# A change to a kernel

A Trainium2 kernel in raw Bass. Each change is traced through the code before it is run; then its result is given, and at the end why.

## The inputs

The reference program's inputs, by name, type and shape:

~~~text
L0_attn_x: float32 [4, 1024, 128]
L0_attn_Wq: float32 [128, 128]
L0_attn_bq: float32 [128]
L0_attn_Wk: float32 [128, 128]
L0_attn_bk: float32 [128]
L0_attn_Wv: float32 [128, 128]
L0_attn_bv: float32 [128]
L0_attn_Wo: float32 [128, 128]
L0_attn_bo: float32 [128]
L0_ffn_centroids: float32 [8, 128]
L0_ffn_ln_g: float32 [8, 128]
L0_ffn_ln_b: float32 [8, 128]
L0_ffn_W1: float32 [8, 128, 512]
L0_ffn_b1: float32 [8, 512]
L0_ffn_W2: float32 [8, 512, 128]
L0_ffn_b2: float32 [8, 128]
L1_attn_Wq: float32 [128, 1024]
L1_attn_Wk: float32 [128, 1024]
L1_attn_Wv: float32 [128, 1024]
L1_attn_Wproj: float32 [1024, 128]
L1_attn_q_rms_w: float32 [64]
L1_attn_k_rms_w: float32 [64]
L1_attn_omega: float32 [16]
L1_attn_u: float32 [16, 64]
L1_ffn_w1_w: float32 [512, 128]
L1_ffn_w1_s: float32 [512]
L1_ffn_w2_w: float32 [512, 128]
L1_ffn_w2_s: float32 [512]
L1_ffn_h1_w: float32 [512, 512]
L1_ffn_h1_s: float32 [512]
L1_ffn_h2_w: float32 [512, 512]
L1_ffn_h2_s: float32 [512]
L1_ffn_w3_w: float32 [128, 512]
L1_ffn_w3_s: float32 [128]
~~~

## The kernel

This version passes the check below. Parts that the changes do not touch are left out, as marked.

~~~python
from contextlib import ExitStack
from itertools import chain
import numpy as np
import concourse.bass as bass
from concourse import mybir
from concourse.alu_op_type import AluOpType as ALU
ACT = mybir.ActivationFunctionType
AX = mybir.AxisListType
F32 = mybir.dt.float32
F32R = mybir.dt.float32r
BF16 = mybir.dt.bfloat16
P = 128
BANK = 512
CHUNK = 512
TILES = CHUNK // P
EPS = 1e-5
POS = 64
MAXROW = 68
MASKED = -1e30
LOWEST = -3e38
class Lane:
    def __init__(self, nc, engine, name, per):
        self.sem, self.engine, self.per, self.base, self.n = nc.alloc_semaphore(name), engine, per, per, 0
# ... lines 24 to 34 left out
def settle(*lanes):
    found, said = [x.n for x in lanes], [x.per for x in lanes]
# ... lines 37 to 39 left out
    for n, _ in enumerate(main):
# ... lines 41 to 45 left out
    for _ in side:
        pass
def barrier(nc):
    nc.all_engine_barrier()
def sbuf(nc, ctx, name, shape, dt=F32):
    return ctx.enter_context(nc.sbuf_tensor(name, shape, dt))
def attention(nc, ps, const, tag, qh, ql, kh, kl, extra, v_of, y_of, groups, heads, seq):
    NB = 4
    W = seq
    IT = seq // P
    HC = seq // BANK
    two = ql is not None and heads == 2
    wide = P // heads
    R = 4 * heads if heads > 2 else 12
    units = [(c, j) for c in range(HC) for j in range((c + 1) * BANK // P)]
    U = len(units) * heads
    assert U % R == 0 and HC == 2 and groups % NB == 0
    RING = 3
    rows = [(t, j0) for t in range(IT) for j0 in range(0, (t + 1) * P, BANK)]
    CH = len(rows) * heads
    assert CH % RING == 0 and U % RING == 0
    n_load = len(qh) + len(kh) + 1 + len(extra) + (len(ql) + len(kl) if two else 0)
    with ExitStack() as ctx:
        QA = [sbuf(nc, ctx, f"{tag}QA{b}", [P, heads, W], F32R) for b in range(NB)]
        KA = [sbuf(nc, ctx, f"{tag}KA{b}", [P, heads, W], F32R) for b in range(NB)]
        QB = [sbuf(nc, ctx, f"{tag}QB{b}", [P, heads, W], F32R) for b in range(NB)] if two else None
        KB = [sbuf(nc, ctx, f"{tag}KB{b}", [P, heads, W], F32R) for b in range(NB)] if two else None
        V = [sbuf(nc, ctx, f"{tag}V{b}", [P, IT, P]) for b in range(NB)]
        prob = sbuf(nc, ctx, f"{tag}prob", [P, R, BANK])
        mx = sbuf(nc, ctx, f"{tag}mx", [P, 2, heads, IT])
        mx2 = sbuf(nc, ctx, f"{tag}mx2", [P, 2, heads, IT // 2])
        negT = sbuf(nc, ctx, f"{tag}negT", [heads * IT, NB, P], F32R)
        spare = sbuf(nc, ctx, f"{tag}spare", [P, RING])
        if two:
            sums = sbuf(nc, ctx, f"{tag}sums", [P, HC, heads, BANK])
        else:
            den = sbuf(nc, ctx, f"{tag}den", [P, BANK])
        rec = sbuf(nc, ctx, f"{tag}rec", [P, TILES * heads])
# ... lines 84 to 88 left out
        O = ps[:, 6, :]
# ... lines 90 to 101 left out
        summed = nc.alloc_semaphore(f"{tag}_summed")
# ... lines 103 to 108 left out
        stored = [nc.alloc_semaphore(f"{tag}_stored{c}") for c in range(HC)]
# ... lines 110 to 121 left out
        def load(g, b, first=True, second=True):
            parts = []
            if first:
                parts += [(QA, r, s) for r, s in qh] + [(KA, r, s) for r, s in kh]
                if two:
                    parts += [(QB, r, s) for r, s in ql] + [(KB, r, s) for r, s in kl]
            if second:
                parts += [(KA if k else QA, r, s) for k, r, s in extra]
            for buf, (r0, r1), src in parts:
                nc.sync.dma_start(buf[b][r0:r1, :, :].bitcast(F32), src(g)).then_inc(ld[b], 16)
            if first:
                nc.sync.dma_start(V[b][:, :, :], v_of(g)).then_inc(ld[b], 16)
        def loaded(engine, r, b):
            engine.wait_ge(ld[b], (r + 1) * 16 * n_load)
        def maxima(g, r, b, h, t, j0):
# ... lines 137 to 143 left out
            j1 = min((t + 1) * P, j0 + BANK)
            s = S1[k % RING]
            diag = j1 == (t + 1) * P
            nc.tensor.matmul(s[:, 0:j1 - j0], QA[b][:, h, t * P:(t + 1) * P], KA[b][:, h, j0:j1], start=True, stop=True).then_inc(s1_full, 1)
            nc.vector.wait_ge(s1_full, n + 1)
            if diag:
                nc.vector.memset(spare[:, k % RING:k % RING + 1], 0.0)
                nc.vector.tensor_tensor_reduce(s[:, 0:j1 - j0], s[:, 0:j1 - j0], const["mask_ij"][:, BANK - (j1 - j0):BANK],
                                               1.0, LOWEST, ALU.add, ALU.max, mx[:, b % 2, h, t:t + 1]).then_inc(s1_free, 1)
            else:
                to = mx2[:, b % 2, h, t - IT // 2:t - IT // 2 + 1]
                nc.vector.tensor_reduce(to, s[:, 0:j1 - j0], axis=AX.X, op=ALU.max).then_inc(s1_free, 1)
        def turn_maxima(g, b, ahead):
            nc.vector.wait_ge(s1_free, (g + 1) * CH + RING)
            upper = mx[:, b % 2, :, IT // 2:IT]
            nc.vector.tensor_tensor(upper, upper, mx2[:, b % 2, :, :], ALU.max).then_inc(mx_done, 1)
            nc.tensor.wait_ge(mx_done, g + 1)
            if ahead:
                nc.tensor.wait_ge(s1_free, (g + 1) * CH + RING + 1)
            nc.tensor.transpose(S1[0][0:heads * IT, 0:P], mx[:, b % 2, :, :].rearrange("p h t -> p (h t)"), const["ident"][:, :]).then_inc(t_full, 1)
            nc.vector.wait_ge(t_full, g + 1)
            nc.vector.tensor_scalar(negT[:, b, :], S1[0][0:heads * IT, 0:P], -1.0, None, ALU.mult).then_inc(neg_full, 1)
            nc.sync.wait_ge(neg_full, g + 2)
            nc.sync.dma_start(QA[b][MAXROW:MAXROW + 1, :, :].bitcast(F32), negT[:, b, :].bitcast(F32)).then_inc(row_full[b], 16)
# ... lines 168 to 170 left out
        def exponentials(g, r, b, u, h):
            c, j = units[u]
            k = u * heads + h
            n = g * U + k
            if k == 0:
                nc.tensor.wait_ge(row_full[b], (r + 1) * 16)
            off = max(0, j * P - c * BANK)
            i0, i1 = c * BANK + off, (c + 1) * BANK
            s = S2[k % RING][:, off:BANK]
            diag = j * P >= c * BANK
            nc.tensor.wait_ge(p_full, n + 1)
            added = diag and not two
            last = nc.tensor.matmul(s, KA[b][:, h, j * P:(j + 1) * P], QA[b][:, h, i0:i1], start=True, stop=not (two or added))
            if two:
                last = nc.tensor.matmul(s, KB[b][:, h, j * P:(j + 1) * P], QB[b][:, h, i0:i1], start=False, stop=True)
            if added:
                last = nc.tensor.matmul(S2[k % RING][:, off:off + P], const["identb"][:, :], const["mask_ji_add"][:, :],
                                        start=False, stop=True)
            last.then_inc(s2_full, 1)
            if diag and not added:
                nc.vector.wait_ge(s2_full, n + 1)
                tile = s[:, 0:P]
                nc.vector.tensor_tensor(tile, tile, const["mask_ji"][:, :], ALU.min).then_inc(s2_masked, 1)
                nc.scalar.wait_ge(s2_masked, masks_before(g, u) + h + 1)
            else:
                nc.scalar.wait_ge(s2_full, n + 1)
            nc.scalar.wait_ge(p_free, n + 1)
            if two:
                nc.scalar.wait_ge(summed, n + 1)
            nc.scalar.activation(prob[:, k % R, off:BANK], s, ACT.Exp).then_inc(p_full, 1)
        def add_up(g, u, h):
            c, j = units[u]
            k = u * heads + h
            off = max(0, j * P - c * BANK)
            pool, total = nc.gpsimd, sums[:, c, h, :]
            if j == 0:
                if h == 0:
                    pool.wait_ge(d_turned, g * HC + c + 1)
                pool.wait_ge(p_full, g * U + k + 1 + RING)
                pool.tensor_tensor(total, prob[:, k % R, :], const["zero"][:, :], ALU.add).then_inc(summed, 1)
                return
            pool.wait_ge(p_full, g * U + k + 1 + RING)
            pool.wait_ge(summed, g * U + k + R - heads + 1)
            pool.tensor_tensor(total[:, off:BANK], total[:, off:BANK], prob[:, k % R, off:BANK], ALU.add).then_inc(summed, 1)
        def values(g, b, u):
            c, j = units[u]
            off = max(0, j * P - c * BANK)
            first, final = j == 0, u + 1 == len(units) or units[u + 1][0] != c
            if first:
                nc.tensor.wait_ge(o_done, g * HC + c + 1)
            nc.tensor.wait_ge(p_full, g * U + (u + 1) * heads + RING)
            for h in range(heads):
                k = u * heads + h
                last = nc.tensor.matmul(O[h * wide:(h + 1) * wide, off:BANK], V[b][:, j, h * wide:(h + 1) * wide],
                                        prob[:, k % R, off:BANK], start=first, stop=final)
            last.then_inc(p_free, heads)
        def copy_den(g, c):
            if two:
                return
            done = sum(1 for x in units if x[0] <= c) * heads
            nc.scalar.wait_ge(p_free, g * U + done + R)
            nc.scalar.activation(den[:, :], O, ACT.Copy).then_inc(d_copied, 1)
        def turn_den(g, c):
            if two:
                nc.tensor.wait_ge(summed, g * U + sum(1 for x in units if x[0] <= c) * heads + R)
# ... lines 236 to 239 left out
                        last = nc.tensor.matmul(D[:, n:n + 1], sums[:, c, h, t * P:(t + 1) * P], const["ones"][:, 0:1], start=True, stop=True)
# ... lines 241 to 243 left out
                    last = nc.tensor.matmul(D[:, t * heads:(t + 1) * heads], den[:, t * P:(t + 1) * P], const["pick"][:, 0:heads],
                                            start=True, stop=True)
            last.then_inc(d_turned, 1)
            nc.vector.wait_ge(d_turned, g * HC + c + 1 + DA)
            nc.vector.reciprocal(rec[:, :], D[:, 0:TILES * heads]).then_inc(r_full, 1)
            nc.vector.wait_ge(r_full, (g * HC + c) * 2 + 1)
            nc.vector.tensor_copy(recw[:, :, :], rec[:, :].unsqueeze(2).to_broadcast([P, TILES * heads, wide])).then_inc(r_full, 1)
        def spread(g, c):
# ... lines 252 to 254 left out
                last = nc.tensor.matmul(D[:, t * P:(t + 1) * P], lhs, const["ident"][:, :], start=True, stop=True)
            last.then_inc(rb_full, 1)
            nc.scalar.wait_ge(rb_full, g * HC + c + 1)
            nc.scalar.activation(recb[:, :], D, ACT.Copy).then_inc(rb_copied, 1)
        def normalise(g, c):
            nc.vector.wait_ge(rb_copied, g * HC + c + 1)
            nc.vector.wait_ge(stored[c], (g + 1) * 16)
            nc.vector.tensor_tensor(oT[:, c, :], O, recb[:, :], ALU.mult).then_inc(o_done, 1)
            nc.sync.wait_ge(o_done, g * HC + c + 2)
            nc.sync.dma_start(y_of(g, c), oT[:, c, :]).then_inc(stored[c], 16)
# ... lines 265 to 321 left out
        def step(g, r, b, r1, r2, more, most):
            b1, b2 = (b + 1) % NB, (b + 2) % NB
            ahead = Maxima(g + 2, r2, b2, most, more)
# ... lines 325 to 327 left out
        def load_when_free(g, b):
            nc.sync.wait_ge(p_free, (g - NB + 1) * U + R)
            load(g, b)
        for b in range(NB):
            n = n_zero = 0
            load(b, b, second=False)
            for buf, pos, engine, copy in ((QA, const["qpos"], nc.vector, nc.vector.tensor_copy), (KA, const["kpos"], nc.gpsimd, nc.scalar.copy)):
                for h in range(heads):
                    copy(buf[b][POS:P, h, :], pos[POS:P, :]).then_inc(setup[b], 1)
                    n += 1
                if not two:
                    engine.memset(buf[b][32:POS, :, :].bitcast(F32), 0.0).then_inc(setup[b], 1)
                    n += 1
                    for h in range(0, heads, 2):
                        nc.scalar.dma_start(buf[b][24:32, h:h + 2, :].bitcast(F32), const["zeros"].partition_broadcast(8)).then_inc(zeroed[b], 16)
                        n_zero += 16
            nc.sync.wait_ge(setup[b], n)
            if n_zero:
                nc.sync.wait_ge(zeroed[b], n_zero)
            load(b, b, first=False)
        nc.vector.sem_inc(neg_full, 1)
        Maxima(0, 0, 0, turn=False).give(1)
        ahead = Maxima(1, 0, 1)
        ahead.give(RING / CH)
        block(0, 0, 0, 0, None, ahead, RING / CH, 1)
        body = groups // NB
        with nc.Fori(0, body - 1) as it:
            nc.disable_value_cache = True
            for b in range(NB):
                g = it * NB + b
                step(g, it, b, it + (b + 1) // NB, it + (b + 2) // NB, True, True)
                load_when_free(g + NB, b)
        for b in range(NB):
            step((body - 1) * NB + b, body - 1, b, body - 1, body - 1, b < 3, b < 2)
        for n in range(lag + 2):
            for action, of_before, x in plan(0, n):
                if of_before:
                    do(action, groups - 1, NB - 1, 1, x)
# ... lines 366 to 371 stand in the diff
        V.did(nc.vector.bn_stats(stats[:, t, :], x[:, t, :]))
    V.need(nc.vector, V.n)
    nc.vector.memset(spare[:, 0:1], 0.0)
    for t in range(TILES):
        V.did(nc.vector.bn_aggr(mv[:, t, :], stats[:, t, :]))
    varied = V.n
    yield
    V.need(nc.scalar, varied)
    root = A.did(nc.scalar.activation(rstd[:, :], mv[:, :, 1], ACT.Sqrt, bias=eps[:, 0:1]))
    yield
    A.need(nc.vector, root)
    V.did(nc.vector.reciprocal(rstd[:, :], rstd[:, :]))
    V.need(nc.vector, V.n)
    for t in range(TILES):
        V.did(nc.vector.tensor_scalar(out[:, t, :], x[:, t, :], mv[:, t, 0:1], rstd[:, t:t + 1],
                                      ALU.subtract, ALU.mult))
    return V.n
def at_once(steps):
    while True:
        try:
            next(steps)
        except StopIteration as end:
            return end.value
def turn(nc, T, A, src, bank, dst, ident):
    for t in range(TILES):
        last = nc.tensor.transpose(bank[:, t * P:(t + 1) * P], src[:, t, :], ident)
# ... lines 398 to 400 left out
def project0(nc, ps, const, ins, scr, tokens, heads):
# ... lines 402 to 404 left out
    with ExitStack() as ctx:
# ... lines 406 to 414 left out
        sem = lambda n: nc.alloc_semaphore(f"p0_{n}")
        w_in, x_in, stored = sem("w_in"), [sem("x_in0"), sem("x_in1")], [sem("stored0"), sem("stored1")]
        turned = sem("turned")
        xT_full = sem("xT_full")
        product = sem("product")
        qk_full = sem("qk_full")
        high_full = sem("high_full")
        v_full = sem("v_full")
        low_full = sem("low_full")
        scaled = sem("scaled")
# ... lines 425 to 428 left out
        def load(c, r, p):
            nc.sync.wait_ge(turned, c + 1)
            nc.sync.dma_start(x[:, p, :, :], ins["x"][bass.ds(c * CHUNK, CHUNK), :].rearrange("(t p) d -> p t d", p=P)).then_inc(x_in[p], 16)
        def transpose(c, r, p):
            nc.tensor.wait_ge(x_in[p], r * 16 + 16)
            nc.tensor.wait_ge(xT_full, c + 1)
            for t in range(TILES):
                last = nc.tensor.transpose(ps[:, p, t * P:(t + 1) * P], x[:, p, t, :], const["ident"][:, :])
            last.then_inc(turned, 1)
            nc.scalar.wait_ge(turned, c + 3)
            nc.scalar.wait_ge(product, c * 6 + 6)
            nc.scalar.activation(xT[:, p, :], ps[:, p, :], ACT.Copy).then_inc(xT_full, 1)
        def project(c, r, p):
# ... lines 442 to 448 left out
            nc.scalar.wait_ge(stored[p], (r + 1) * 16 * STORES)
# ... lines 450 to 453 left out
            for n in range(2):
                nc.scalar.wait_ge(qk_full, c * 2 + n + 3)
                nc.scalar.activation(high[:, p, n, :], full[:, p, n, :], ACT.Copy).then_inc(high_full, 1)
            nc.vector.wait_ge(stored[p], (r + 1) * 16 * STORES)
            for t in range(TILES):
                nc.vector.wait_ge(product, c * 6 + t + 15)
                nc.vector.tensor_tensor(v[:, p, t, :], ps[:, 4 + t, :], bv[:, :], ALU.add).then_inc(v_full, 1)
# ... lines 461 to 463 left out
        def store(c, r, p):
            at = bass.ds(c * CHUNK, CHUNK)
            nc.sync.wait_ge(v_full, c * 4 + 8)
            nc.sync.wait_ge(low_full, c * 2 + 6)
            nc.sync.dma_start(scr["v0"][at, :].rearrange("(t p) n -> p t n", p=P), v[:, p, :, :]).then_inc(stored[p], 16)
            for n, name in enumerate(("q0", "k0")):
                nc.sync.dma_start(scr[name][0, :, at], high[:, p, n, :].bitcast(F32)).then_inc(stored[p], 16)
                nc.sync.dma_start(scr[name][1, :, at], low[:, p, n, :].bitcast(F32)).then_inc(stored[p], 16)
# ... lines 472 to 479 left out
        nc.vector.tensor_scalar(bq[:, :], bq[:, :], scale, None, ALU.mult).then_inc(scaled, 1)
# ... lines 481 to 493 left out
        for p in range(2):
            nc.sync.wait_ge(stored[p], 16 * STORES * (chunks // 2 + 1))
        barrier(nc)
def middle(nc, ps, const, ins, scr, tokens, experts, hidden, heads, dim):
# ... lines 498 to 500 left out
    HD = heads * dim
    PAIRS = HD // P
    with ExitStack() as ctx:
# ... lines 504 to 515 left out
        G = sbuf(nc, ctx, "mG", [P, heads])
        om, om1, slopes = (sbuf(nc, ctx, f"m{n}", [P, heads]) for n in ("om", "om1", "slopes"))
        iota = sbuf(nc, ctx, "miota", [P, TILES, experts])
        eps, spare = sbuf(nc, ctx, "meps", [P, 1]), sbuf(nc, ctx, "mspare", [P, 1])
# ... lines 520 to 538 left out
        sem = lambda n: nc.alloc_semaphore(f"m_{n}")
        w_first, w_expert, w_rest, c_in, j_in = sem("w_first"), sem("w_expert"), sem("w_rest"), sem("c_in"), sem("j_in")
        out_x, out_g, out_v, out_qk = sem("out_x"), sem("out_g"), sem("out_v"), sem("out_qk")
        s0, s1 = sem("setup_v"), sem("setup_a")
# ... lines 543 to 558 left out
        def prepare():
# ... lines 560 to 575 left out
            nc.sync.dma_start(scr["ku"], usq[:, :]).then_inc(w_rest, 16)
            nc.sync.wait_ge(w_rest, n_rest + 16)
            nc.sync.dma_start(sq[:, 0:HD], scr["ku"].rearrange("h d -> (h d)").partition_broadcast(P)).then_inc(w_rest, 16)
# ... lines 579 to 586 left out
            nc.scalar.activation(om1[:, :], om1[:, :], ACT.Exp, scale=-1.0).then_inc(s1, 1)
# ... lines 588 to 594 left out
        ident = const["ident"][:, :]
# ... lines 596 to 602 left out
        def load(c, T, V, A):
            at = bass.ds(c * CHUNK, CHUNK)
            for lane in (T, V, A):
                lane.need(nc.sync, lane.n)
            nc.sync.dma_start(y[:, :, :], scr["y0"][:, at].rearrange("(k p) n -> p k n", p=P)).then_inc(c_in, 16)
            nc.sync.dma_start(x[:, :, :], ins["x"][at, :].rearrange("(t p) d -> p t d", p=P)).then_inc(c_in, 16)
# ... lines 609 to 724 left out
        def after(c, T, V, A):
            at = bass.ds(c * CHUNK, CHUNK)
# ... lines 727 to 737 left out
            def multiply(k):
                t, kind = items[k]
# ... lines 740 to 742 left out
                bank = 3 + k % 2 * 2
# ... lines 744 to 759 left out
            def reduce(k):
                t, kind = items[k]
# ... lines 762 to 768 left out
            def scale(k):
                t, kind = items[k]
# ... lines 771 to 784 left out
            def transpose(k, half):
                t, kind = items[k]
                if kind == 2:
                    return
                V.need(nc.tensor, out_at[k][1])
                if evac:
                    V.need(nc.tensor, evac[-1])
                else:
                    A.need(nc.tensor, zc)
                for m in range(4):
                    b = half * 4 + m
                    last = nc.tensor.transpose(ps[:, 7, m * P:(m + 1) * P], qk[:, kind, b * P:(b + 1) * P], ident)
                turned[k] = T.did(last)
                if kind == 0 and half == 0:
                    nc.vector.wait_ge(out_qk, c * 64 * TILES + (t + 1) * 64)
                    nc.scalar.wait_ge(out_qk, c * 64 * TILES + (t + 1) * 64)
                T.need(nc.scalar, turned[k])
                wn = (wqn, wkn)[kind]
                view = ps[:, 7, :].rearrange("p (m i) -> p m i", i=P)
                to = slice(half * 4, half * 4 + 4)
                hi = A.did(nc.scalar.activation(high[:, kind, to, :], view, ACT.Copy, scale=wn[:, 0:1]))
                A.need(nc.vector, hi)
                evac.append(V.did(nc.vector.scalar_tensor_tensor(low[:, kind, to, :], view, wn[:, 0:1],
                                                                 high[:, kind, to, :].bitcast(F32), ALU.mult, ALU.subtract)))
                if kind == 1 and half == 1:
                    V.need(nc.sync, evac[-1])
                    for n, name in enumerate(("q1", "k1")):
                        for part, buf in enumerate((high, low)):
                            nc.sync.dma_start(scr[name][part, :, at][:, t * P:(t + 1) * P].rearrange("(k p) i -> p k i", p=P),
                                              buf[:, n, :, :].bitcast(F32)).then_inc(out_qk, 16)
# ... lines 815 to 833 left out
        def gates(c, T, V, A):
            at = bass.ds(c * CHUNK, CHUNK)
# ... lines 836 to 897 left out
        T, V, A = lanes("l", PER["T"], PER["V"], PER["A"])
# ... lines 899 to 910 left out
        for part in (ending, after, gates):
# ... lines 912 to 917 left out
def final(nc, ps, const, ins, scr, result, tokens, hidden, kc):
    PER = {"T": 19, "V": 36, "A": 15}
    FC = hidden // P
    with ExitStack() as ctx:
# ... lines 922 to 926 left out
        eps, spare = sbuf(nc, ctx, "feps", [P, 1]), sbuf(nc, ctx, "fspare", [P, 1])
# ... lines 928 to 932 left out
        wp_in, w_in, c_in, out, s0 = (nc.alloc_semaphore(f"f_{n}") for n in ("wp_in", "w_in", "c_in", "out", "s0"))
        weights = [(w1[:, :], ins["fw1"]), (w2[:, :], ins["fw2"]), (sc[:, :, :], ins["fsc"]), (h1[:, :, :], ins["fh1"]),
                   (h2[:, :, :], ins["fh2"]), (w3[:, :, :], ins["fw3"]), (s3[:, :], ins["fs3"].partition_broadcast(P))]
        nc.sync.dma_start(wp[:, :, :], ins["wproj"]).then_inc(wp_in, 16)
# ... lines 937 to 940 left out
        ident = const["ident"][:, :]
# ... lines 942 to 944 left out
        def load(c, T, V, A):
            at = bass.ds(c * CHUNK, CHUNK)
            for lane in (T, V, A):
                lane.need(nc.sync, lane.n)
            nc.sync.dma_start(y[:, :, :], scr["y1"][:, at].rearrange("(k p) n -> p k n", p=P)).then_inc(c_in, 16)
            nc.sync.dma_start(x[:, :, :], scr["x2"][at, :].rearrange("(t p) d -> p t d", p=P)).then_inc(c_in, 16)
        def before(c, T, V, A):
            V.need(nc.tensor, V.n)
            A.need(nc.tensor, A.n)
            nc.tensor.wait_ge(c_in, c * 32 + 32)
            nc.vector.wait_ge(c_in, c * 32 + 32)
# ... lines 956 to 970 left out
        def network(T, V, A):
            ring = []
            def bank():
# ... lines 974 to 1014 left out
        def after(c, T, V, A):
# ... lines 1016 to 1032 left out
            nc.sync.dma_start(result[bass.ds(c * CHUNK, CHUNK), :].rearrange("(t p) d -> p t d", p=P), res[:, :, :]).then_inc(out, 16)
# ... lines 1034 to 1048 left out
        for _ in before(0, *first):
# ... lines 1050 to 1054 left out
        barrier(nc)
        T, V, A = lanes("l", PER["T"], PER["V"], PER["A"])
# ... lines 1057 to 1065 left out
        barrier(nc)
        final_lanes = lanes("e", 0, 0, 0)
        step(steps - 1, *final_lanes, True, False)
        for _ in after(steps - 1, *final_lanes):
            pass
        nc.sync.wait_ge(out, 16 * (steps + 1))
def build(nc, ins, result, B, S, upto=5):
    tokens = B * S
    H0, H1, DIM1 = 16, 16, 64
    D0 = P // H0
    ps = nc.alloc_psum_tensor("ps", [P, 8, BANK], F32)
    def scratch(name, shape):
        return nc.dram_tensor(name, shape, F32, kind="Internal").ap()
    scr = {"q0": scratch("s_q0", [2, P, tokens]), "k0": scratch("s_k0", [2, P, tokens]), "v0": scratch("s_v0", [tokens, 512]),
# ... lines 1080 to 1083 left out
    with ExitStack() as ctx:
        const = {n: sbuf(nc, ctx, f"c_{n}", s, d) for n, s, d in (
            ("ident", [P, P], F32), ("identb", [P, P], BF16), ("mask_ji_add", [P, P], BF16), ("mask_ij", [P, BANK], BF16), ("mask_ji", [P, P], F32),
            ("ones", [P, 1], F32), ("zero", [P, BANK], F32), ("pick", [P, 4], F32))}
        c_in, c_set = nc.alloc_semaphore("c_in"), nc.alloc_semaphore("c_set")
        with ExitStack() as tmp:
            mask, mask_add, zero = sbuf(nc, tmp, "c_mask", [P, P]), sbuf(nc, tmp, "c_mask_add", [P, P]), sbuf(nc, tmp, "c_zero0", [1, 4 * S])
            for d, s in ((const["ident"], ins["ident"]), (mask, ins["mask_ij"]), (mask_add, ins["mask_ji_add"]), (const["mask_ji"], ins["mask_ji"]), (const["pick"], ins["pick"])):
                nc.sync.dma_start(d[:, :], s).then_inc(c_in, 16)
            nc.vector.memset(const["mask_ij"][:, :], 0.0).then_inc(c_set, 1)
            nc.vector.memset(const["zero"][:, :], 0.0).then_inc(c_set, 1)
            nc.vector.memset(const["ones"][:, :], 1.0).then_inc(c_set, 1)
            nc.vector.memset(zero[:, :], 0.0).then_inc(c_set, 1)
            nc.vector.wait_ge(c_in, 80)
            nc.vector.tensor_copy(const["identb"][:, :], const["ident"][:, :]).then_inc(c_set, 1)
            nc.vector.tensor_copy(const["mask_ji_add"][:, :], mask_add[:, :]).then_inc(c_set, 1)
            nc.vector.wait_ge(c_set, 1)
            nc.vector.tensor_copy(const["mask_ij"][:, BANK - P:BANK], mask[:, :]).then_inc(c_set, 1)
            nc.sync.wait_ge(c_set, 7)
            nc.sync.dma_start(scr["zero"].rearrange("(a n) -> a n", a=1), zero[:, :]).then_inc(c_in, 16)
            nc.sync.wait_ge(c_in, 96)
            barrier(nc)
# ... lines 1106 to 1108 left out
        def batch(g, per):
            return g // per, g % per
        def head_rows(src, part, per, heads, dim):
            def of(g):
                b, m = batch(g, per)
                return src[part, bass.ds(m * (heads * dim), heads * dim), bass.ds(b * S, S)].rearrange("(h d) i -> d h i", d=dim)
            return of
        def values_of(src, per):
            def of(g):
                b, m = batch(g, per)
                return src[bass.ds(b * S, S), bass.ds(m * P, P)].rearrange("(t p) n -> p t n", p=P)
            return of
        def out_of(dst, per):
            def of(g, c):
                b, m = batch(g, per)
                return dst[bass.ds(m * P, P), bass.ds(b * S + c * BANK, BANK)]
            return of
        def zeros_for(heads):
            return lambda g: scr["zero"].rearrange("(a h n) -> a h n", a=1, n=S)[:, 0:heads, :]
        if upto >= 2:
            with ExitStack() as pos:
                p_in = nc.alloc_semaphore("a0_p_in")
                const["qpos"], const["kpos"] = sbuf(nc, pos, "c_qpos", [P, S]), sbuf(nc, pos, "c_kpos", [P, S])
                nc.sync.dma_start(const["qpos"][POS:P, :], ins["qpos"]).then_inc(p_in, 16)
                nc.sync.dma_start(const["kpos"][POS:P, :], ins["kpos0"]).then_inc(p_in, 16)
                nc.vector.wait_ge(p_in, 32)
                nc.scalar.wait_ge(p_in, 32)
                per = H0 // 4
                rows = [head_rows(scr["q0"], part, per, 4, D0) for part in range(2)]
                krows = [head_rows(scr["k0"], part, per, 4, D0) for part in range(2)]
                attention(nc, ps, const, "a0",
                          [((0, 8), rows[0]), ((8, 16), rows[0]), ((16, 24), rows[1])], None,
                          [((0, 8), krows[0]), ((8, 16), krows[1]), ((16, 24), krows[0])], None,
                          [(False, (MAXROW, MAXROW + 1), zeros_for(4))], values_of(scr["v0"], per), out_of(scr["y0"], per), B * per, 4, S)
# ... lines 1143 to 1165 stand in the diff
    f = np.float32
    x = a["L0_attn_x"]
    B, S, _ = x.shape
    E, _, F = a["L0_ffn_W1"].shape
    C = np.ascontiguousarray
    o = {"x": x.reshape(B * S, P)}
    o["wq0"], o["wk0"] = C(a["L0_attn_Wq"].T), C(a["L0_attn_Wk"].T)
    o["bq0"], o["bk0"] = a["L0_attn_bq"].reshape(P, 1), a["L0_attn_bk"].reshape(P, 1)
    wv = np.zeros((P, 16, 32), f)
    wv[:, :, 0:8] = a["L0_attn_Wv"].T.reshape(P, 16, 8)
    bv = np.zeros((16, 32), f)
    bv[:, 0:8] = a["L0_attn_bv"].reshape(16, 8)
    bv[:, 8] = 1.0
    o["wv0"], o["bv0"] = wv.reshape(P, 512), bv.reshape(512)
    wo = np.zeros((16, 32, P), f)
    wo[:, 0:8] = a["L0_attn_Wo"].T.reshape(16, 8, P)
    o["wo0"] = C(wo.reshape(4, P, P).transpose(1, 0, 2))
    o["bo0"] = a["L0_attn_bo"]
    o["cent"] = C(a["L0_ffn_centroids"].T)
    o["ln_g"], o["ln_b"] = C(a["L0_ffn_ln_g"].T), C(a["L0_ffn_ln_b"].T)
    o["w1"] = C(a["L0_ffn_W1"].transpose(1, 0, 2))
    o["b1"] = C(a["L0_ffn_b1"].reshape(E, F // P, P).transpose(2, 0, 1))
    o["w2"] = C(a["L0_ffn_W2"].reshape(E, F // P, P, P).transpose(2, 0, 1, 3))
    o["b2"] = a["L0_ffn_b2"]
    o["wq1"], o["wk1"], o["wv1"] = a["L1_attn_Wq"], a["L1_attn_Wk"], a["L1_attn_Wv"]
    o["wproj"] = C(a["L1_attn_Wproj"].reshape(8, P, P).transpose(1, 0, 2))
    o["qn"] = np.concatenate([a["L1_attn_q_rms_w"]] * 2).reshape(P, 1)
    o["kn"] = np.concatenate([a["L1_attn_k_rms_w"]] * 2).reshape(P, 1)
    o["kn_row"], o["u"], o["omega"] = a["L1_attn_k_rms_w"], a["L1_attn_u"], a["L1_attn_omega"]
    o["fw1"], o["fw2"] = C(a["L1_ffn_w1_w"].T), C(a["L1_ffn_w2_w"].T)
    o["fh1"] = C(a["L1_ffn_h1_w"].T.reshape(4, P, 512).transpose(1, 0, 2))
    o["fh2"] = C(a["L1_ffn_h2_w"].T.reshape(4, P, 512).transpose(1, 0, 2))
    o["fw3"] = C(a["L1_ffn_w3_w"].T.reshape(4, P, P).transpose(1, 0, 2))
    o["fs3"] = a["L1_ffn_w3_s"]
    o["fsc"] = C(np.stack([a[f"L1_ffn_{n}_s"].reshape(4, P) for n in ("w1", "w2", "h1", "h2")]).transpose(2, 0, 1))
    o["ident"] = np.eye(P, dtype=f)
    upper = np.triu(np.ones((P, P), f), 1)
    o["mask_ij"] = upper * f(MASKED)
    o["mask_ji_add"] = upper.T * f(MASKED)
    o["mask_ji"] = np.where(upper.T > 0, f(MASKED), -f(LOWEST))
    pos = np.arange(S, dtype=f) - f(S // 2)
    q = np.zeros((P - POS, S), f)
    q[0] = q[1] = -pos
    q[2] = q[3] = 1.0
    k0 = np.zeros((P - POS, S), f)
    k0[0], k0[2], k0[MAXROW - POS] = 1.0, pos, 1.0
    k1 = np.zeros((P - POS, S), f)
    k1[MAXROW - POS] = 1.0
    o["qpos"], o["kpos0"], o["kpos1"] = q, k0, k1
# ... lines 1215 to 1220 stand in the diff
    return o, B, S
def kernel(**inputs):
    import concourse.bacc as bacc
    from concourse.bass_utils import run_bass_kernel_spmd
    arrays, B, S = layout({k: np.asarray(v) for k, v in inputs.items()})
    nc = bacc.Bacc("TRN2", target_bir_lowering=False, num_devices=1)
    given, ins = {}, {}
    for name, a in arrays.items():
        given[f"in_{name}"] = np.ascontiguousarray(a)
        ins[name] = nc.dram_tensor(f"in_{name}", a.shape, mybir.dt.from_np(a.dtype), kind="ExternalInput").ap()
    result = nc.dram_tensor("out_0", (B * S, P), F32, kind="ExternalOutput").ap()
    build(nc, ins, result, B, S)
    r = run_bass_kernel_spmd(nc, [given], core_ids=[0])
    return r.results[0]["out_0"].reshape(B, S, P)
~~~

## The check

Each version is built for the chip and then run in the instruction-level simulator with its race detector on. The run must end, and the outputs must be finite and agree with the reference within bounds. A version can fail by a data race, a semaphore race, a deadlock, NaN or inf, wrong values, a read of memory that it has not written, or a refusal by the build. The simulator fills memory that was never written with NaN and refuses most reads of bytes that still belong to an earlier tile.

## Change 1, to the kernel above

~~~diff
--- before.py
+++ after.py
@@ -366,6 +366,298 @@
         for c in range(HC):
             nc.sync.wait_ge(stored[c], 16 * (groups + 1))
         barrier(nc)
+def attend_pairs(nc, ps, const, ins, scr, B, S, heads, dim):
+    NB, NP, RING, CH = 4, 4, 2, S // BANK
+    PAIRS = heads // 2
+    G, IT = B * PAIRS, S // P
+    EXT, ROW = 2 * dim // 2, 68
+    units = [(c, j) for c in range(CH) for j in range((c + 1) * TILES)]
+    NU = len(units)
+    LAST = {c: max(u for u, (cu, _) in enumerate(units) if cu == c) for c in range(CH)}
+    rows = [(h, t, j0) for h in range(2) for t in range(IT) for j0 in range(0, (t + 1) * P, BANK)]
+    HALF, NM = NU // 2, len(rows)
+    share = [2, 3, 3, 2, 0, 2] + [2] * 6
+    assert G % NB == 0 and sum(share[:HALF]) == NM // 2 == sum(share[HALF:])
+    def jobs(g, u):
+        found = []
+        if u == 4 and g > 0:
+            found.append(("den", g - 1, 0))
+        if u == HALF and g + 1 < G:
+            found.append(("turn", g + 1, 0))
+        if u in (2, 3) and g > 1:
+            found.append(("spread", g - 2, u - 2))
+        x = g + 1 if u < HALF else g + 2
+        if x < G and g < G:
+            done = sum(share[:u]) if u < HALF else sum(share[HALF:u])
+            found += [("max", x, (NM // 2 if u < HALF else 0) + done + k) for k in range(share[u])]
+        return found
+    ahead = [("max", 0, k) for k in range(NM)] + [("turn", 0, 0)] + [("max", 1, k) for k in range(NM // 2)]
+    slots = [(g, u) for g in range(G + 2) for u in range(NU) if g < G or u < NU]
+    order = ahead + [job for g, u in slots for job in jobs(g, u)]
+    at = {job: d for d, job in enumerate(order)}
+    freed = [0]
+    for kind, _, _ in order:
+        freed.append(freed[-1] + (kind != "den"))
+    def unit(g, u):
+        return g * NU + u
+    def added(g, u):
+        return g * (NU - CH) + sum(1 for c, j in units[:u] if j)
+    with ExitStack() as ctx:
+        QA, KA, QB, KB = ([sbuf(nc, ctx, f"a1{n}{b}", [P, 2, S], F32R) for b in range(NB)] for n in ("QA", "KA", "QB", "KB"))
+        V = [sbuf(nc, ctx, f"a1V{b}", [P, IT, P]) for b in range(NB)]
+        prob = [sbuf(nc, ctx, f"a1prob{r}", [P, 2, BANK]) for r in range(NP)]
+        total = [[sbuf(nc, ctx, f"a1sum{r}{c}", [P, 2, BANK]) for c in range(CH)] for r in range(2)]
+        raw = [[sbuf(nc, ctx, f"a1raw{r}{c}", [P, BANK]) for c in range(CH)] for r in range(2)]
+        out = [sbuf(nc, ctx, f"a1out{c}", [P, BANK]) for c in range(CH)]
+        den, rec = sbuf(nc, ctx, "a1den", [P, BANK]), sbuf(nc, ctx, "a1rec", [P, BANK])
+        hi, parts = sbuf(nc, ctx, "a1hi", [P, BANK], F32R), sbuf(nc, ctx, "a1parts", [P, BANK], F32R)
+        ones = sbuf(nc, ctx, "a1ones", [P, 32])
+        pick = sbuf(nc, ctx, "a1pick", [P, CH, P], F32R)
+        odd = sbuf(nc, ctx, "a1odd", [P, 1])
+        mx, mx2 = sbuf(nc, ctx, "a1mx", [P, 2, 2, IT]), sbuf(nc, ctx, "a1mx2", [P, 2, 2, IT // 2])
+        neg = sbuf(nc, ctx, "a1neg", [2 * IT, 2, P], F32R)
+        spare = sbuf(nc, ctx, "a1spare", [P, RING])
+        SD = [ps[:, r, :] for r in range(RING)]
+        SE = [ps[:, 2 + 2 * r:4 + 2 * r, :] for r in range(2)]
+        O = [ps[:, 6 + c, :] for c in range(CH)]
+        sem = lambda n: nc.alloc_semaphore(f"a1_{n}")
+        loaded = [sem(f"loaded{b}") for b in range(NB)]
+        row_in = [sem(f"row_in{b}") for b in range(NB)]
+        stored = [sem(f"stored{c}") for c in range(CH)]
+        job_full, job_free = sem("job_full"), sem("job_free")
+        scored, weighed, valued, summed = sem("scored"), sem("weighed"), sem("valued"), sem("summed")
+        o_kept, den_kept, rec_full, hi_full, parts_full = sem("o_kept"), sem("den_kept"), sem("rec_full"), sem("hi_full"), sem("parts_full")
+        max_full, c_in, c_set = sem("max_full"), sem("c_in"), sem("c_set")
+        def load(x):
+            b, (n, m) = x % NB, divmod(x, PAIRS)
+            tok, dims = slice(n * S, n * S + S), slice(m * P, m * P + P)
+            heads_of = lambda name, part: scr[name][part, dims, tok].rearrange("(h d) i -> d h i", d=dim)
+            if x >= NB:
+                nc.sync.wait_ge(valued, unit(x - NB, NU - 1) + 1)
+            for buf, r0, src in ((KA, 0, heads_of("k1", 0)), (QA, 0, heads_of("q1", 0)),
+                                 (KA, EXT, scr["g1"].rearrange("(a h) n -> a h n", a=4)[:, m * 2:m * 2 + 2, tok]),
+                                 (KB, 0, heads_of("k1", 1)), (KB, dim, heads_of("k1", 0)),
+                                 (QB, 0, heads_of("q1", 0)), (QB, dim, heads_of("q1", 1))):
+                n_rows = src.shape[0]
+                nc.sync.dma_start(buf[b][r0:r0 + n_rows, :, :].bitcast(F32), src).then_inc(loaded[b], 16)
+            nc.sync.dma_start(V[b][:, :, :], scr["v1"][tok, dims].rearrange("(t p) n -> p t n", p=P)).then_inc(loaded[b], 16)
+        N_LOAD = 8
+        def store(x, c):
+            n, m = divmod(x, PAIRS)
+            nc.sync.wait_ge(job_free, freed[at["spread", x, c] + 1])
+            nc.sync.dma_start(scr["y1"][m * P:m * P + P, n * S + c * BANK:n * S + c * BANK + BANK], out[c][:, :]).then_inc(stored[c], 16)
+        def sync_program():
+            for x in range(NB):
+                load(x)
+            for g, u in slots:
+                if u == 2 and 1 <= g and g - 1 + NB < G:
+                    load(g - 1 + NB)
+                if u in (2, 3) and g > 1:
+                    store(g - 2, u - 2)
+            for c in range(CH):
+                nc.sync.wait_ge(stored[c], 16 * G)
+        def tensor_program():
+            pe = nc.tensor
+            def job(d):
+                kind, x, k = order[d]
+                b, bank = x % NB, SD[d % RING]
+                if d >= RING:
+                    if order[d - RING][0] == "den":
+                        pe.wait_ge(den_kept, order[d - RING][1] + 1)
+                    else:
+                        pe.wait_ge(job_free, freed[d - RING + 1])
+                if kind == "max":
+                    h, t, j0 = rows[k]
+                    j1 = min((t + 1) * P, j0 + BANK)
+                    if k == 0:
+                        pe.wait_ge(loaded[b], (x // NB + 1) * 16 * N_LOAD)
+                        if x == 0:
+                            pe.wait_ge(c_set, SETS)
+                    last = pe.matmul(bank[:, 0:j1 - j0], QA[b][0:ROW, h, t * P:(t + 1) * P], KA[b][0:ROW, h, j0:j1], start=True, stop=True)
+                elif kind == "turn":
+                    pe.wait_ge(max_full, x + 1)
+                    last = pe.transpose(bank[0:2 * IT, 0:P], mx[:, x % 2, :, :].rearrange("p h t -> p (h t)"), const["ident"][:, :])
+                elif kind == "den":
+                    pe.wait_ge(summed, added(x + 1, 0))
+                    for c in range(CH):
+                        for h in range(2):
+                            r = 32 * (2 * c + h)
+                            last = pe.matmul(bank[r:r + 32, :], ones[:, :], total[x % 2][c][:, h, :], start=True, stop=True)
+                else:
+                    pe.wait_ge(parts_full, x + 1)
+                    last = pe.matmul(bank[:, :], pick[:, k, :], parts[:, :], start=True, stop=True)
+                last.then_inc(job_full, 1)
+            def scores(g, u):
+                (c, j), n, b = units[u], unit(g, u), g % NB
+                off = max(0, j * P - c * BANK)
+                if u == 0:
+                    pe.wait_ge(row_in[b], (g // NB + 1) * 16)
+                if n >= 2:
+                    pe.wait_ge(weighed, n - 1)
+                diag = j * P >= c * BANK
+                for h in range(2):
+                    s = SE[n % 2][:, h, off:BANK]
+                    keys, queries = slice(j * P, (j + 1) * P), slice(c * BANK + off, (c + 1) * BANK)
+                    pe.matmul(s, KA[b][0:ROW + 1, h, keys], QA[b][0:ROW + 1, h, queries], start=True, stop=False)
+                    last = pe.matmul(s, KB[b][:, h, keys], QB[b][:, h, queries], start=False, stop=not diag)
+                    if diag:
+                        last = pe.matmul(SE[n % 2][:, h, off:off + P], const["identb"][:, :], const["mask_ji_add"][:, :], start=False, stop=True)
+                last.then_inc(scored, 1)
+            def values(g, u):
+                (c, j), n, b = units[u], unit(g, u), g % NB
+                off = max(0, j * P - c * BANK)
+                if j == 0 and g > 0:
+                    pe.wait_ge(o_kept, (g - 1) * CH + c + 1)
+                pe.wait_ge(weighed, n + 1)
+                p = weights_of(g, u)
+                for h in range(2):
+                    last = pe.matmul(O[c][h * dim:(h + 1) * dim, off:BANK], V[b][:, j, h * dim:(h + 1) * dim], p[:, h, off:BANK],
+                                     start=j == 0, stop=u == LAST[c])
+                last.then_inc(valued, 1)
+            for d in range(len(ahead)):
+                job(d)
+            d = len(ahead)
+            for g, u in slots:
+                if g < G:
+                    scores(g, u)
+                for _ in jobs(g, u):
+                    job(d)
+                    d += 1
+                n = unit(g, u) - 2
+                if 0 <= n < G * NU:
+                    values(*divmod(n, NU))
+        def weights_of(g, u):
+            c, j = units[u]
+            return total[g % 2][c] if j == 0 else prob[added(g, u) % NP]
+        def vector_program():
+            dve = nc.vector
+            def job(d):
+                kind, x, k = order[d]
+                bank = SD[d % RING]
+                if kind == "den":
+                    return
+                dve.wait_ge(job_full, d + 1)
+                if kind == "max":
+                    h, t, j0 = rows[k]
+                    w = min((t + 1) * P, j0 + BANK) - j0
+                    if j0 + w == (t + 1) * P:
+                        dve.memset(spare[:, d % RING:d % RING + 1], 0.0)
+                        dve.tensor_tensor_reduce(bank[:, 0:w], bank[:, 0:w], const["mask_ij"][:, BANK - w:BANK], 1.0, LOWEST, ALU.add, ALU.max,
+                                                 mx[:, x % 2, h, t:t + 1]).then_inc(job_free, 1)
+                    else:
+                        dve.tensor_reduce(mx2[:, x % 2, h, t - IT // 2:t - IT // 2 + 1], bank[:, 0:w], axis=AX.X, op=ALU.max).then_inc(job_free, 1)
+                    if k == NM - 1:
+                        dve.wait_ge(job_free, freed[d + 1])
+                        upper = mx[:, x % 2, :, IT // 2:IT]
+                        dve.tensor_tensor(upper, upper, mx2[:, x % 2, :, :], ALU.max).then_inc(max_full, 1)
+                elif kind == "turn":
+                    dve.tensor_scalar(neg[:, x % 2, :], bank[0:2 * IT, 0:P], -1.0, None, ALU.mult).then_inc(job_free, 1)
+                else:
+                    dve.wait_ge(o_kept, x * CH + k + 1)
+                    if x:
+                        dve.wait_ge(stored[k], 16 * x)
+                    dve.tensor_tensor(out[k][:, :], bank[:, :], raw[x % 2][k][:, :], ALU.mult).then_inc(job_free, 1)
+            dve.memset(ones[:, :], 1.0).then_inc(c_set, 1)
+            dve.wait_ge(c_in, 16 * 4)
+            for b in range(NB):
+                for h in range(2):
+                    dve.tensor_copy(QA[b][EXT:ROW + 1, h, :], qpos[EXT:ROW + 1, :]).then_inc(c_set, 1)
+            dve.tensor_copy(pick[:, :, :], picks[:, :, :]).then_inc(c_set, 1)
+            for d in range(len(ahead)):
+                job(d)
+            d = len(ahead)
+            for g, u in slots:
+                for _ in jobs(g, u):
+                    job(d)
+                    d += 1
+                if u in (5, 7, 9, 11) and 0 < g <= G:
+                    part = slice((u - 5) // 2 * P, (u - 5) // 2 * P + P)
+                    dve.wait_ge(den_kept, g)
+                    if g > 1:
+                        dve.wait_ge(parts_full, g - 1)
+                    dve.reciprocal(rec[:, part], den[:, part]).then_inc(rec_full, 1)
+                if u == 1 and g > 1:
+                    dve.wait_ge(hi_full, g - 1)
+                    if g > 2:
+                        dve.wait_ge(job_full, at["spread", g - 3, CH - 1] + 1)
+                    dve.scalar_tensor_tensor(parts[:, :], hi[:, :].bitcast(F32), odd[:, 0:1], rec[:, :], ALU.mult, ALU.add).then_inc(parts_full, 1)
+        def scalar_program():
+            act = nc.scalar
+            act.wait_ge(c_in, 16 * 4)
+            for b in range(NB):
+                for h in range(2):
+                    act.copy(KA[b][EXT:ROW + 1, h, :], kpos[EXT:ROW + 1, :]).then_inc(c_set, 1)
+            def exponentials(g, u):
+                (c, j), n = units[u], unit(g, u)
+                off = max(0, j * P - c * BANK)
+                act.wait_ge(scored, n + 1)
+                if j == 0:
+                    if g > 1:
+                        act.wait_ge(job_full, at["den", g - 2, 0] + 1)
+                elif added(g, u) >= NP:
+                    act.wait_ge(summed, added(g, u) - NP + 1)
+                    act.wait_ge(valued, ring_unit[added(g, u) - NP] + 1)
+                act.activation(weights_of(g, u)[:, :, off:BANK], SE[n % 2][:, :, off:BANK], ACT.Exp).then_inc(weighed, 1)
+            def row(x):
+                act.wait_ge(job_free, freed[at["turn", x, 0] + 1])
+                act.dma_start(QA[x % NB][ROW:ROW + 1, :, :].bitcast(F32), neg[:, x % 2, :].bitcast(F32)).then_inc(row_in[x % NB], 16)
+            def keep(x, c):
+                act.wait_ge(valued, unit(x, LAST[c]) + 1)
+                if x > 1:
+                    act.wait_ge(job_free, freed[at["spread", x - 2, c] + 1])
+                act.activation(raw[x % 2][c][:, :], O[c], ACT.Copy).then_inc(o_kept, 1)
+            row(0)
+            for g, u in slots:
+                if g < G:
+                    exponentials(g, u)
+                if u == 2 and 0 < g <= G:
+                    keep(g - 1, 1)
+                if u == HALF and g < G:
+                    keep(g, 0)
+                if u == 5 and 0 < g <= G:
+                    act.wait_ge(job_full, at["den", g - 1, 0] + 1)
+                    if g > 1:
+                        act.wait_ge(rec_full, 4 * (g - 1))
+                    act.activation(den[:, :], SD[at["den", g - 1, 0] % RING], ACT.Copy).then_inc(den_kept, 1)
+                if u == 8 and g + 1 < G:
+                    row(g + 1)
+                if u == 0 and g > 1:
+                    act.wait_ge(rec_full, 4 * (g - 1))
+                    if g > 2:
+                        act.wait_ge(parts_full, g - 2)
+                    act.activation(hi[:, :], rec[:, :], ACT.Copy).then_inc(hi_full, 1)
+        def gpsimd_program():
+            pool = nc.gpsimd
+            for g in range(G):
+                for u, (c, j) in enumerate(units):
+                    if j == 0:
+                        continue
+                    off = max(0, j * P - c * BANK)
+                    pool.wait_ge(weighed, unit(g, u) + 1)
+                    if j == 1:
+                        pool.wait_ge(valued, unit(g, u - 1) + 1)
+                    elif added(g, u):
+                        pool.wait_ge(summed, added(g, u))
+                    t = total[g % 2][c][:, :, off:BANK]
+                    pool.tensor_tensor(t, t, weights_of(g, u)[:, :, off:BANK], ALU.add).then_inc(summed, 1)
+        ring_unit = [unit(g, u) for g in range(G) for u, (_, j) in enumerate(units) if j]
+        SETS = 1 + 2 * NB + 1 + 2 * NB
+        with ExitStack() as tmp:
+            qpos, kpos = prob_view(prob, 0), prob_view(prob, 1)
+            picks = total[0][0][:, 0, 0:CH * P].rearrange("p (c m) -> p c m", c=CH)
+            nc.sync.dma_start(qpos[EXT:P, :], ins["qpos"]).then_inc(c_in, 16)
+            nc.sync.dma_start(kpos[EXT:P, :], ins["kpos1"]).then_inc(c_in, 16)
+            nc.sync.dma_start(picks, ins["pick1"]).then_inc(c_in, 16)
+            nc.sync.dma_start(odd[:, :], ins["odd"]).then_inc(c_in, 16)
+            nc.sync.wait_ge(c_set, SETS)
+            sync_program()
+            tensor_program()
+            scalar_program()
+            vector_program()
+            gpsimd_program()
+            barrier(nc)
+def prob_view(prob, r):
+    return prob[r][:, :, :].rearrange("p h n -> p (h n)")
 def layernorm(nc, V, A, x, out, stats, mv, rstd, eps, spare, after):
     V.need(nc.vector, after)
     for t in range(TILES):
@@ -1143,23 +1435,7 @@
         if upto >= 3:
             middle(nc, ps, const, ins, scr, tokens, 8, 512, H1, DIM1)
         if upto >= 4:
-            with ExitStack() as pos:
-                p_in = nc.alloc_semaphore("a1_p_in")
-                const["qpos"], const["kpos"] = sbuf(nc, pos, "c_qpos1", [P, S]), sbuf(nc, pos, "c_kpos1", [P, S])
-                nc.sync.dma_start(const["qpos"][POS:P, :], ins["qpos"]).then_inc(p_in, 16)
-                nc.sync.dma_start(const["kpos"][POS:P, :], ins["kpos1"]).then_inc(p_in, 16)
-                nc.vector.wait_ge(p_in, 32)
-                nc.scalar.wait_ge(p_in, 32)
-                per = H1 // 2
-                q = [head_rows(scr["q1"], part, per, 2, DIM1) for part in range(2)]
-                k = [head_rows(scr["k1"], part, per, 2, DIM1) for part in range(2)]
-                def slopes_of(g):
-                    b, m = batch(g, per)
-                    return scr["g1"].rearrange("(a h) n -> a h n", a=4)[:, bass.ds(m * 2, 2), bass.ds(b * S, S)]
-                attention(nc, ps, const, "a1", [((0, 64), q[0])], [((0, 64), q[0]), ((64, 128), q[1])],
-                          [((0, 64), k[0])], [((0, 64), k[1]), ((64, 128), k[0])],
-                          [(True, (POS, POS + 4), slopes_of), (False, (MAXROW, MAXROW + 1), zeros_for(2))],
-                          values_of(scr["v1"], per), out_of(scr["y1"], per), B * per, 2, S)
+            attend_pairs(nc, ps, const, ins, scr, B, S, H1, DIM1)
         if upto >= 5:
             final(nc, ps, const, ins, scr, result, tokens, 512, H1 * DIM1 // P)
 def layout(a):
@@ -1215,6 +1491,11 @@
     o["jpos"] = C(np.tile(pos, B).reshape(B * S // CHUNK, TILES, P).transpose(0, 2, 1))
     o["slopes"] = np.array([2.0 ** (-(n + 1) / 2) for n in range(16)], f)
     o["iota"] = np.tile(np.arange(E, dtype=f) - E, (TILES, 1))
+    o["pick1"] = np.zeros((P, 2, P), f)
+    for c in range(2):
+        for h in range(2):
+            o["pick1"][32 * (2 * c + h):32 * (2 * c + h) + 2, c, 64 * h:64 * h + 64] = 1.0
+    o["odd"] = -(np.arange(P) % 2).astype(f).reshape(P, 1)
     o["pick"] = np.zeros((P, 4), f)
     for n in range(4):
         o["pick"][32 * n + 8, n] = 1.0
~~~

### Trace

1. Hunk by hunk.
- Hunk 1 adds `attend_pairs` and `prob_view`. SBUF: `QA/KA/QB/KB/V` ×4, `prob` ×4, `total`, `raw`, `out`, `den`, `rec`, `hi`, `parts` and small tiles. PSUM: `SD` banks 0-1, `SE` banks 2-5, `O` banks 6-7. It adds about two dozen semaphores and five per-engine programs, all but GpSimd's driven by `slots`, `jobs` and `order`.
- Hunk 2 replaces the second `attention` call, with its position tiles and `a1_p_in` waits, by `attend_pairs`.
- Hunk 3 adds the inputs `pick1` [128,2,128] and `odd` [128,1].

2. Constants. `attention` asserts `HC == 2`, so S = 1024, CH = 2, IT = 8. `units` holds 4 + 8 = 12 entries, so NU = 12 and HALF = 6. Each head has 4 + 4·2 = 12 rows, so NM = 24. `share` sums to 12 and 12, as the assert wants. `PAIRS` = 8 and G = 8B. `added(g, 0)` is 10g, because two of the twelve units have j = 0.

3. Space, in bytes per partition. The sixteen Q/K tiles take 131072, `V` 16384, `prob` 16384, `total` 16384, `raw` 8192, `out` 4096, and `den`, `rec`, `hi`, `parts` 8192: 200704. The small tiles add about 2380 and the printed constants about 4628, giving roughly 207712. The Trainium skill's SBUF page gives about 208 KiB usable, 212992 bytes. The sum fits; lines 1106 to 1108 are left out.

4. Setup. Who writes the scratch views before use? Four DMAs raise `c_in` to 64, and VectorE and ScalarE wait for 64. `c_set` gets 1 + 8 + 1 from VectorE and 8 from ScalarE, which is 18 = `SETS`. The sync queue waits for it before the loads, and TensorE before its first job. The first exponential overwrites `total[0][0]` (the `picks` view) only after `scored`, which follows `pe.wait_ge(c_set, SETS)`. Position rows 64..68 are copied before loads overwrite KA rows 64..67. No clash.

5. Loads. Seven copies plus `V` give N_LOAD = 8, so `loaded[b]` rises by 128 per round. Reload of x waits for `valued` ≥ `unit(x-4, 11) + 1`. Matmuls complete in program order per the skill's TensorE page, so every earlier read of those buffers is done. The max matmuls use rows 0..67, leaving row 68 to the `row` DMA, which `row_in` guards.

6. Banks. `SE[n % 2]` is rewritten after `pe.wait_ge(weighed, n - 1)`, so unit n-2 has been read. `O[c]` restarts after `o_kept` ≥ (g-1)·2 + c + 1; the `keep` order is (0,0), (0,1), (1,0), so the count agrees. An `SD` bank is reused after `job_free` ≥ `freed[d - RING + 1]`, or after `den_kept` when the older job was a den. The four den matmuls write quadrants 0, 32, 64 and 96 of one bank, each with its own start, and the PSUM page makes zero regions per quadrant. These accesses are ordered.

7. Is the probability ring safe? For a = `added(g, u)` ≥ 4, ScalarE waits for `summed` ≥ a-3 and for `valued` of the unit that held slot a-4. At u = 5, a = 10g + 3, so `summed` ≥ 10g and `valued` of (g-1, 11), which TensorE issues in slot (g, 1). That is met in time. The in-place add at j = 1 waits for `valued` of the j = 0 unit, so `values` has read `total` first. The chunk-start write into `total[g % 2]` waits for den g-2.

8. Den to parts, at a middle g. In slot (g,4) TensorE does den g-1, waiting for `summed` ≥ 10g. In slot (g,5) ScalarE copies it, after `rec_full` ≥ 4(g-1). VectorE takes reciprocals at u = 5, 7, 9, 11. In slot (g+1,0) `hi` waits for `rec_full` ≥ 4g, and in slot (g+1,1) `parts` waits for `hi_full` ≥ g. In slot (g+1,2) the spread for x = g-1 waits for `parts_full` ≥ x+1 = g. TensorE's job two after den waits for `den_kept`, but `scores(g, 5)` comes before it, so ScalarE can reach its copy. There is no cycle here.

9. The last trips. `slots` reads `for g in range(G + 2) for u in range(NU) if g < G or u < NU`. The filter `u < NU` is always true, so all twelve u of g = G and g = G+1 are kept. What does `jobs` yield there?
- At g = G: spread G-2 at u = 2 and 3, and den G-1 at u = 4. The turn and max jobs are off. Den G-1 waits for `summed` ≥ `added(G, 0)` = 10G.
- At g = G+1: spread G-1 at u = 2 and 3. At u = 4 the line `if u == 4 and g > 0:` has no upper bound, so `("den", G, 0)` is appended.

10. Does that extra den have a way to be met? `order` contains it, and `tensor_program` calls `job(d)` for each entry of `jobs(g, u)`. The bank wait is fine: two jobs earlier is spread (G-1, 0), which VectorE frees. Then comes `pe.wait_ge(summed, added(x + 1, 0))` with x = G, hence 10(G+1) = 10G + 10. The only increments of `summed` are in `gpsimd_program`, which runs `for g in range(G)` and skips j = 0: exactly 10 per group, 10G in all. For B = 1 that is 80 against a wait for 90. No other engine increments `summed`, so TensorE waits for ever.

11. Could something skip the wait? `scores` is guarded by `g < G`, `values` by `n < G * NU`, and ScalarE's and VectorE's den work by `0 < g <= G`. The TensorE den branch has no guard. VectorE returns on a den without waiting, and nothing consumes den G, but TensorE must still pass the wait before `barrier(nc)` and `final`. The other engines then block in the barrier.

12. Anything met earlier? Operand kinds: `pick` and `parts` are both F32R and rounded by engine writes; `ones` and `total` are both F32; GpSimd touches only SBUF; the PSUM writes by VectorE are fp32. `odd` is 0 or -1, so odd partitions hold rec - hi, and `pick1` adds an even and an odd row of each quadrant, which is right. `neg[x % 2]` is rewritten only after TensorE has passed `row_in` for x-2. No race or refusal shows in the printed lines.

13. Weighing. The one fault found is certain on every schedule: the den job for the non-existent group G in slot (G+1, 4), whose wait for 10G + 10 exceeds the total of 10G increments. All earlier work runs, so the forecast is that the run stops in a hang with TensorE on `summed`.

Verdict before the run: it deadlocks (chance of passing: 3 in 100).

### Result

The version deadlocked.

~~~text
DeadlockException: Deadlock detected!
simulate(): machine quiescent with 21 timeline(s) still parked — deadlock:
  The program has branches, so an instruction said to be still to come may never run.
  Core 0: PE is stuck at I-26031 (Matmult, kernel.py:485): a1_summed (Sem185) is 320 and must be >= 330. Everything found on this core that adds to it has run; PL I-31821 (TensorTensor, kernel.py:642) is the last in program order.
  Core 0: SP is stuck at I-31829 (EventSemaphore, just before kernel.py:1228): barrier_Pool_Activation_PE_DVE_SP_release (Sem97) is 0 and must be >= 1. PL I-31832 (EventSemaphore, just after kernel.py:642) would add 4, but comes 1 instruction after I-31831, where PL is stuck; 2 more instructions would add to it.
  Core 0: PL is stuck at I-31831 (EventSemaphore, just after kernel.py:642): barrier_Pool_Activation_PE_DVE_SP_gather (Sem96) is 3 and must be >= 4. PE I-31824 (Drain, just before kernel.py:1250) would add 1, but comes 4 instructions after I-26031, where PE is stuck; 8 more instructions would add to it.
  Core 0: DVE is stuck at I-3
~~~

## Trying a fix

Steps 9 and 10 found it. PE's stuck Matmult is the first of `("den", G, 0)`: `a1_summed` stands at 320 = 10G with G = 32, and `added(G + 1, 0)` asks for 330. The SP and PL lines are barrier waits behind it; the DVE line is cut.

~~~diff
--- before.py
+++ after.py
@@ -381,5 +381,5 @@
     def jobs(g, u):
         found = []
-        if u == 4 and g > 0:
+        if u == 4 and 0 < g <= G:
             found.append(("den", g - 1, 0))
         if u == HALF and g + 1 < G:
~~~

The bound matches ScalarE's `0 < g <= G`, so dens 0 to G-1 remain and the last waits for 320, which is reached. The removed job was the last entry of `order`, so no bank, `at` index or `freed` count before it moves. All earlier work had run without a reported race. What remains is `final`, which was not reached in this run, and the comparison of values, which the hang may have hidden. Chance of passing: 88 in 100.

The patched version passed the check.

The run confirms that the bounded guard lets the program end without a reported race and with values in bounds, `final` included; the patched version was not run on a chip. The patch cures the fault and gives up no overlap and no part of the change. The filter `g < G or u < NU` in `slots` still drops nothing; with `jobs` bounded that is harmless, and it needs no mending.

## Why change 1 failed

A wait above the total of all increments never passes; this rule comes from the code and the message. A chip (not run) would hang as well, because the semaphore never gets there. Before the change the second layer went through `attention`, whose closing loop calls `do(action, groups - 1, NB - 1, 1, x)` only under `if of_before:`, so the drain named the last real group and no group after it.

The trace in hindsight. The forecast before the first run was right. Steps 9 and 10 decided it, and both hold. Step 3 noted left-out lines beside its space sum, and this program built and ran. The patched version keeps the rest of the change, and its pass settles for the simulator the ring, bank and setup questions of steps 4 to 8 and 12. Step 11's barrier consequence also shows in the message for SP and PL.

To carry over. When one job list with drain slots past the last group drives several engine programs, run the drain slots by hand: compare each kind's guard across the programs, and each wait's target with the total its producer loop can supply.
